# A change to a kernel

A Trainium2 kernel in raw Bass. Each change is traced through the code before it is run; then its result is given, and at the end why.

## The inputs

From the reference program:

~~~python
kernel_name = 'mk_gnn_ffn_d1_gnn_r32_b158f8'
~~~

The reference program's inputs, by name, type and shape:

~~~text
x: float32 [3125, 256]
src: int32 [50000]
dst: int32 [50000]
edge_weight: float32 [50000]
L0_gnn_w_nbr: float32 [256, 256]
L0_gnn_w_own: float32 [256, 256]
L0_gnn_bias: float32 [256]
L0_ffn_Wr: float32 [256, 8]
L0_ffn_br: float32 [8]
L0_ffn_ln_g: float32 [8, 256]
L0_ffn_ln_b: float32 [8, 256]
L0_ffn_W1: float32 [8, 256, 1024]
L0_ffn_b1: float32 [8, 1024]
L0_ffn_W2: float32 [8, 1024, 256]
L0_ffn_b2: float32 [8, 256]
~~~

## The kernel

This version passes the check below. Parts that the changes do not touch are left out, as marked.

~~~python
from contextlib import ExitStack
import concourse.bass as bass
from concourse import mybir
P = 128
F32 = mybir.dt.float32
I32 = mybir.dt.int32
U32 = mybir.dt.uint32
ALU = mybir.AluOpType
ACT = mybir.ActivationFunctionType
AX = mybir.AxisListType
ds = bass.ds
FRONT = 32
CG = 8
RING = 3
EPS = 1e-5
BUCKET = 4096
EDGES_A_ROW = 16
ROOT_SEED = float(0x5F3759DF - (3 << 23) - (1 << 31))
def gnn_moe(nc, x, src_t, dst_t, wgt_t, w_nbr, w_own, bias, Wr, br, W1x, W2, out):
    D = x.shape[1]
    NROW = x.shape[0]
    NT = NROW // P
    N = 3125
    NCH = src_t.shape[1]
    NG = NCH // CG
    E = br.shape[0]
    H = W2.shape[1] // E // D * P
    KD, KH = D // P, H // P
    WX = W1x.shape[1]
    AT_B1, AT_G, AT_B, AT_B2 = KD * H, KD * H + KH, KD * H + KH + KD, KD * H + KH + 2 * KD
    ROW = D + 2
    TG = 5
    NTG = NT // TG
    BY_ACT = 4
    NXG = 3
    SLOTS = RING * CG
    Q = 4
    NQ = SLOTS // Q
    LEAD = 6
    EARLY = 2 * (NT + 1 - LEAD)
    SURE = -(-2 * N // P)
    MT = (2 * N + E * (P - 1)) // P
    TRASH = NROW
    PAD_AT = E * BUCKET
    NW, NX, NY = 3, 4, 4
    assert NG == 2 * NT - 1 and KD == 2 and NT == TG * NTG and WX == AT_B2 + D
    assert FRONT + N <= NROW and NROW + P <= BUCKET and EARLY <= SURE
    def enough(a):
        return min((a + LEAD + 2) // 2, NT - 1)
    ctx = ExitStack()
    with ctx:
        def sb(name, cols, dt=F32, parts=P):
            return ctx.enter_context(nc.sbuf_tensor(name, [parts, cols], dt))
        def bank(name, n=1):
            return ctx.enter_context(nc.psum_tensor(name, [P, n, 512], F32))
        def sem(name):
            return ctx.enter_context(nc.semaphore(name))
        tab = nc.dram_tensor("tab", [NROW, D], F32).ap()
        sums = nc.dram_tensor("sums", [NROW, D], F32).ap()
        buckets = nc.dram_tensor("buckets", [PAD_AT + 2 * P, ROW], F32).ap()
        w2_sb = sb("w2_sb", E * KH * D)
        wx = sb("wx", NW * WX)
        xg_stage = [wx[:, k * TG * D:(k + 1) * TG * D] for k in range(NXG)]
        G = sb("G", SLOTS * D)
        S = sb("S", SLOTS * P)
# ... lines 66 to 85 left out
        eps_sb = sb("eps_sb", 1)
        pad = sb("pad", ROW)
        stat, mv = sb("stat", 2 * TG * 6), sb("mv", NT * 2)
        rstd, nmr_x = sb("rstd", NT), sb("nmr_x", NT)
# ... lines 90 to 100 left out
        masks, both = sb("masks", 2 * 2 * E), sb("both", 2 * E)
# ... lines 102 to 105 left out
        waiting, key, most, hot, at_e, at_f = (
            sb("waiting", E), sb("key", E), sb("most", 1), sb("hot_e", E), sb("at_e", E), sb("at_f", 1))
        tile_row, tile_e, tile_used = sb("tile_row", MT, I32), sb("tile_e", MT, I32), sb("tile_used", MT, I32)
        pad_f, pad_row = sb("pad_f", E), sb("pad_row", E, I32)
        xe, xe_t = sb("xe", NX * ROW), sb("xe_t", 2 * KD * P)
        y, y_idx = sb("y", NY * D), sb("y_idx", NY, I32)
# ... lines 112 to 115 left out
        ps_x = bank("ps_x")
# ... lines 117 to 131 left out
        s_ready, group_done, group_added = sem("s_ready"), sem("group_done"), sem("group_added")
        own_ready, own_tr, own_copied, nbr_done, x1_ready, x1_out = (
            sem("own_ready"), sem("own_tr"), sem("own_copied"), sem("nbr_done"), sem("x1_ready"), sem("x1_out"))
        z_ready, z_tr, z_copied, zn_scale, zn_ready = (
            sem("z_ready"), sem("z_tr"), sem("z_copied"), sem("zn_scale"), sem("zn_ready"))
        logit_done, logit_taken, masks_ready, gap_ready, th_ready = (
            sem("logit_done"), sem("logit_taken"), sem("masks_ready"), sem("gap_ready"), sem("th_ready"))
        rank_done, rank_taken, place_ready, in_bucket = (
            sem("rank_done"), sem("rank_taken"), sem("place_ready"), sem("in_bucket"))
        tile_ready, pads_ready, pads_out = sem("tile_ready"), sem("pads_ready"), sem("pads_out")
        trash_out = sem("trash_out")
        w_in = [sem(f"w_in{k}") for k in range(NW)]
# ... lines 144 to 147 left out
        xn_v = tab.rearrange("(g t p) d -> g p t d", g=NTG, p=P)
        def tiles_of(i):
            return (2 * (i - LEAD), 2 * (i - LEAD) + 1) if i >= LEAD else (None, None)
        block = ctx.enter_context(nc.Block())
        @block.sync
        def _(sp):
# ... lines 154 to 173 left out
            for k in range(NXG):
                sp.wait_ge(xn_out[k], 16 * len(range(k, NTG, NXG)))
            def store(t):
                sp.wait_ge(x1_ready, t + 1)
                if t:
                    sp.wait_ge(x1_out, 16 * t)
                sp.dma_start(out[t * P:(t + 1) * P, :], xs[:, t * D:(t + 1) * D]).then_inc(x1_out, 16)
            def weights(a):
                sp.wait_ge(tile_ready, a + 1)
                e = sp.value_load(tile_e[0:1, a:a + 1], min_val=0, max_val=E - 1)
                if a >= NW:
                    sp.wait_ge(m_yb, a - NW + 1)
                sp.dma_start(wx[:, a % NW * WX:(a % NW + 1) * WX], W1x[ds(e * P, P), :]).then_inc(w_in[a % NW], 16)
            def tokens(a):
                sp.wait_ge(tile_ready, a + 1)
                r = sp.value_load(tile_row[0:1, a:a + 1], min_val=0, max_val=PAD_AT - P)
                sp.wait_ge(in_bucket, 32 * (enough(a) + 1))
                if a > EARLY:
                    sp.wait_ge(pads_out, 16 * E)
                if a >= NX:
                    sp.wait_ge(m_y, a - NX + 1)
                sp.dma_start(xe[:, a % NX * ROW:(a % NX + 1) * ROW], buckets[ds(r, P), :]).then_inc(xe_in[a % NX], 16)
            for e in range(E):
                sp.dma_start(w2_sb[:, e * KH * D:(e + 1) * KH * D], W2[:, e * KH * D:(e + 1) * KH * D]
                             ).then_inc(w2_in, 16)
            sp.wait_ge(pool_step, 6)
            sp.dma_start(out[TRASH:TRASH + P, :], pad[:, 0:D]).then_inc(trash_out, 16)
            for i in range(NT + 1):
                if i >= 1:
                    store(i - 1)
                a, b = tiles_of(i + 1)
                if a is not None and b < EARLY:
                    weights(a)
                    tokens(a)
                    tokens(b)
                    weights(b)
            sp.wait_ge(pads_ready, 2)
            for e in range(E):
                r = sp.value_load(pad_row[0:1, e:e + 1], min_val=0, max_val=PAD_AT - P)
                sp.dma_start(buckets[ds(r, P), :], pad[:, :]).then_inc(pads_out, 16)
            for a in range(EARLY, SURE):
                weights(a)
                tokens(a)
            for a in range(SURE, MT):
                sp.wait_ge(tile_ready, a + 1)
                with sp.If(sp.value_load(tile_used[0:1, a:a + 1], min_val=0, max_val=1)):
                    weights(a)
                    tokens(a)
            sp.wait_ge(pads_out, 16 * E)
            sp.wait_ge(x1_out, 16 * NT)
            sp.wait_ge(trash_out, 16)
        @block.gpsimd
        def _(pool):
            for t, v in ((ident, 0.0), (lower, 1.0), (ones, 1.0), (eps_sb, EPS), (pad, 0.0), (so_far, 0.0)):
                pool.memset(t[:, :], v).then_inc(pool_step, 1)
            for k, v in enumerate((1.0, 64.0, 16.0, 4.0)):
                pool.memset(roots[:, k:k + 1], v).then_inc(consts_ready, 1)
            for k, v in enumerate((-0.5, 0.5)):
                pool.memset(halves[:, k:k + 1], v).then_inc(consts_ready, 1)
            pool.wait_ge(pool_step, 6)
            pool.affine_select(out=ident[:, :], in_=ident[:, :], compare_op=ALU.not_equal, fill=1.0, base=0,
# ... lines 235 to 237 left out
            def iota(to, pattern, base, by_row):
                pool.iota(to, pattern, base=base, channel_multiplier=by_row,
                          allow_small_or_imprecise_dtypes=True).then_inc(consts_ready, 1)
            iota(iota_f[:, :], [[1, P]], 0, 0)
            iota(rel_base[:, :], [[-(P // 2), NG], [0, CG]], FRONT, 0)
            iota(iota_e[:, :], [[0, 2], [1, E]], 0, 0)
            iota(bucket_at[:, :], [[BUCKET, E]], 0, 0)
            iota(node_id[:, :], [[P, NT]], 0, 1)
            iota(pid[:, :], [[1, 1]], 0, 1)
            iota(own_place_i[:, :], [[0, 2]], 0, 1)
            iota(trash_at[:, :], [[P, 2]], PAD_AT, 1)
            pool.iota(pad[:, D:D + 1], [[1, 1]], base=TRASH, channel_multiplier=1,
                      allow_small_or_imprecise_dtypes=True).then_inc(pads_ready, 1)
            def gather(to, at, done):
                pool.indirect_dma_start(out=to, out_offset=None, in_=tab,
                                        in_offset=bass.IndirectOffsetOnAxis(ap=at, axis=0)).then_inc(done, 16)
# ... lines 254 to 256 left out
            pool.wait_ge(bad_ready, 1)
            bad = pool.value_load(bad_i[0:1, 0:1], min_val=0, max_val=1)
            with pool.If(bad):
                with pool.Fori(0, NT) as w:
                    with pool.Fori(0, NG) as g:
                        pool.wait_ge(r_done, w * NG + g + 1)
                        pool.tensor_copy(r_stage[:, :], idx[:, ds(g * CG, CG)]).then_inc(r_staged, 1)
                        pool.wait_ge(r_staged, w * NG + g + 1)
                        pool.sem_inc(carried, 1)
                        for k in range(CG):
                            gather(G[:, k * D:(k + 1) * D], r_stage[:, k:k + 1], r_gathered[k])
                    pool.wait_ge(r_added, w * NG + NG + 1)
                    pool.sem_inc(carried, 1)
                    pool.dma_start(sums[ds(w * P, P), :], y[:, 0:D]).then_inc(r_out, 16)
                pool.wait_ge(r_out, 16 * NT)
                pool.wait_ge(r_tab, 1)
                pool.dma_start(tab, sums).then_inc(r_out, 16)
                pool.wait_ge(r_out, 16 * NT + 16)
                pool.sem_inc(carried, 1)
            def gathers(g):
                if g >= RING:
                    pool.wait_ge(group_done, g - RING + 1)
                for c in range(g * CG, (g + 1) * CG):
                    s = c % SLOTS
                    gather(G[:, s * D:(s + 1) * D], idx[:, c:c + 1], gathered[c // Q % NQ])
            def to_buckets(t):
                pool.wait_ge(place_ready, t + 1)
                pool.wait_ge(zn_ready, t + 1)
                if t:
                    pool.wait_ge(in_bucket, 32 * t)
                b = t % 2
                for k in range(2):
                    pool.indirect_dma_start(
                        out=buckets, out_offset=bass.IndirectOffsetOnAxis(ap=place_i[:, 2 * b + k:2 * b + k + 1], axis=0),
                        in_=zrow[:, (2 * b + k) * ROW:(2 * b + k + 1) * ROW], in_offset=None).then_inc(in_bucket, 16)
            def add_rows(a):
                pool.wait_ge(m_y, a + 1)
                if a:
                    pool.wait_ge(m_sum, 16 * a)
                pool.wait_ge(x1_out, 16 * (enough(a) + 1))
                if a > EARLY:
                    pool.wait_ge(trash_out, 16)
                k = a % NY
                pool.indirect_dma_start(
                    out=out, out_offset=bass.IndirectOffsetOnAxis(ap=y_idx[:, k:k + 1], axis=0),
                    in_=y[:, k * D:(k + 1) * D], in_offset=None, compute_op=ALU.add).then_inc(m_sum, 16)
            for i in range(NT + 1):
                if 2 * i < NG:
                    gathers(2 * i)
                if i >= 2:
                    to_buckets(i - 2)
                if 2 * i + 1 < NG:
                    gathers(2 * i + 1)
                a = tiles_of(i - 1)[0]
                if a is not None:
                    if a:
                        add_rows(a - 1)
                    add_rows(a)
            to_buckets(NT - 1)
            for a in range(EARLY - 3, SURE):
                add_rows(a)
            pool.wait_ge(m_sum, 16 * SURE)
            for a in range(SURE, MT):
                pool.wait_ge(tile_ready, a + 1)
                with pool.If(pool.value_load(tile_used[0:1, a:a + 1], min_val=0, max_val=1)):
                    add_rows(a)
                    pool.wait_ge(m_sum, 16 * a + 16)
                    pool.sem_inc(carried, 1)
        @block.vector
        def _(dve):
            steps = [0]
            def step(ins):
                ins.then_inc(dve_step, 1)
                steps[0] += 1
                return steps[0]
            def after(n):
                dve.wait_ge(dve_step, n)
            def row_stats(g):
                dve.wait_ge(x_in[g], 16)
                o = g % 2 * TG * 6
                for t in range(TG):
                    last = dve.bn_stats(stat[:, o + t * 6:o + t * 6 + 6],
                                        xs[:, (g * TG + t) * D:(g * TG + t + 1) * D])
                after(step(last))
                for t in range(TG):
                    last = dve.bn_aggr(mv[:, 2 * (g * TG + t):2 * (g * TG + t) + 2], stat[:, o + t * 6:o + t * 6 + 6])
                last.then_inc(var_ready, 1)
# ... lines 344 to 385 left out
            dve.wait_ge(bad_summed, 1)
            after(step(dve.tensor_scalar(bad_i[:, :], ps_x[:, 0, 0:1], 1.0, None, ALU.min)))
            dve.sem_inc(bad_ready, 1)
            dve.wait_ge(small_in, 5 * 16)
            dve.wait_ge(wgt_in, 16)
            bad = dve.value_load(bad_i[0:1, 0:1], min_val=0, max_val=1)
            with dve.If(bad):
                acc = y[:, 0:D]
                dve.memset(acc, 0.0).then_inc(r_clear, 1)
                dve.sem_inc(r_added, 1)
                with dve.Fori(0, NT) as w:
                    with dve.Fori(0, NG) as g:
                        dve.wait_ge(r_done, w * NG + g + 1)
                        dve.wait_ge(r_clear, w + 1)
                        for k in range(CG):
                            last = dve.tensor_scalar(S[:, k * P:(k + 1) * P], iota_f[:, :],
                                                     dst_row[:, ds(g * CG + k, 1)], wgt_sb[:, ds(g * CG + k, 1)],
                                                     ALU.is_equal, ALU.mult)
                        last.then_inc(r_s, 1)
                        dve.wait_ge(r_done, w * NG + g + 2)
                        dve.wait_ge(r_added, w * NG + g + 1)
                        dve.tensor_tensor(acc, acc, ps_x[:, 0, 0:D], ALU.add).then_inc(r_added, 1)
                    dve.wait_ge(r_out, 16 * w + 16)
# ... lines 409 to 432 left out
            def one_hot(g, k):
                c = g * CG + k
                if g >= NG:
                    return
                s = c % SLOTS
                if k == 0 and g >= RING:
                    dve.wait_ge(group_done, g - RING + 1)
                last = dve.tensor_scalar(S[:, s * P:(s + 1) * P], iota_f[:, :], rel[:, c:c + 1], wgt_sb[:, c:c + 1],
                                         ALU.is_equal, ALU.mult)
                if k == CG - 1:
                    last.then_inc(s_ready, 1)
            def add_group(g):
                t, odd = g // 2, g % 2
                dve.wait_ge(group_done, g + 1)
                if g:
                    dve.wait_ge(group_added, g)
                if odd and t >= 2:
                    dve.wait_ge(nbr_done, t - 1)
                half = P // 2
                ps = ps_agg[:, odd, 0:KD * P].rearrange("p (k n) -> p k n", k=KD)
                old = agg_v[:, t % 3, :, odd * half:(odd + 1) * half]
                new = agg_v[:, (t + odd) % 3, :, (1 - odd) * half:(2 - odd) * half]
                if g:
                    dve.tensor_tensor(old, old, ps[:, :, 0:half], ALU.add)
                else:
                    dve.tensor_copy(old, ps[:, :, 0:half])
                dve.tensor_copy(new, ps[:, :, half:P]).then_inc(group_added, 1)
            def inverse_root(var, k, n, hots):
# ... lines 461 to 472 left out
                for j in range(3):
# ... lines 474 to 477 left out
                    after(n)
                    to = r[:, j + 2:j + 3] if j < 2 else r[:, 5:6]
                    n = step(dve.scalar_tensor_tensor(out=to, in0=r[:, 4:5], scalar=-3.0, in1=r[:, j + 1:j + 2],
                                                      op0=ALU.add, op1=ALU.mult))
                return r[:, 5:6], n
            def with_bias(t):
                dve.wait_ge(own_ready, t + 1)
                return step(dve.tensor_tensor(xs[:, t * D:(t + 1) * D], xs[:, t * D:(t + 1) * D], bias_sb[:, :], ALU.add))
            def x1_and_z(t, n):
                at = xs[:, t * D:(t + 1) * D]
                after(n)
                dve.wait_ge(nbr_done, t + 1)
                dve.tensor_tensor(at, at, ps_x[:, 0, 0:D], ALU.add).then_inc(x1_ready, 1)
                dve.wait_ge(x1_ready, t + 1)
                after(step(dve.bn_stats(st1[:, :], at)))
                n = step(dve.bn_aggr(mv1[:, :], st1[:, :]))
                rs, n = inverse_root(mv1[:, 1:2], 0, n, NG)
                after(n)
                if t:
                    dve.wait_ge(z_tr, t)
                    dve.wait_ge(zn_ready, t)
                dve.tensor_scalar(z[:, :], at, mv1[:, 0:1], rs, ALU.subtract, ALU.mult).then_inc(z_ready, 1)
            def zn_scale_of(t, hots):
                dve.wait_ge(z_ready, t + 1)
                n = step(dve.bn_stats(st2[:, :], z[:, :]))
                one_hot(hots, 0)
                after(n)
                n = step(dve.bn_aggr(mv2[:, :], st2[:, :]))
                rs, n = inverse_root(mv2[:, 1:2], 1, n, hots)
                one_hot(hots, 6)
                one_hot(hots, 7)
                after(n)
                dve.scalar_tensor_tensor(out=nmr[:, :], in0=mv2[:, 0:1], scalar=-1.0, in1=rs, op0=ALU.mult, op1=ALU.mult
                                         ).then_inc(zn_scale, 1)
            def route(t, hots):
                edge = {0: 0, NT - 1: 1}.get(t)
                m = masks[:, t % 2 * 2 * E:(t % 2 + 1) * 2 * E]
                m_v = m.rearrange("p (k e) -> p k e", k=2)
                bo = both[:, t % 2 * E:(t % 2 + 1) * E]
                dve.wait_ge(logit_done, t + 1)
                n = step(dve.tensor_tensor(lg[:, :], ps_l, br_sb[:, :], ALU.add))
                one_hot(hots, 0)
                after(n)
                n = step(dve.max(m8[:, :], lg[:, :]))
                one_hot(hots, 1)
                after(n)
                n = step(dve.max_index(i8[:, :], m8[:, :], lg[:, :]))
                dve.tensor_tensor(gap[:, :], m8[:, 1:2], m8[:, 0:1], ALU.subtract).then_inc(gap_ready, 1)
                one_hot(hots, 2)
                after(n)
                n = step(dve.tensor_copy(i_f[:, :], i8[:, 0:2]))
                one_hot(hots, 3)
                after(n)
                n = step(dve.tensor_tensor(m_v, iota_e[:, :].rearrange("p (k e) -> p k e", k=2),
                                           i_f[:, :].rearrange("p (k a) -> p k a", a=1).to_broadcast([P, 2, E]),
                                           ALU.is_equal))
                one_hot(hots, 4)
                after(n)
                if edge is not None:
                    after(step(dve.tensor_scalar(m, m, inner[:, edge:edge + 1], None, ALU.mult)))
                n = step(dve.tensor_tensor(bo, m[:, 0:E], m[:, E:2 * E], ALU.add))
                one_hot(hots, 5)
                after(n)
                dve.tensor_tensor(so_far[:, (t + 1) * E:(t + 2) * E], so_far[:, t * E:(t + 1) * E], bo, ALU.add
                                  ).then_inc(masks_ready, 1)
                one_hot(hots, 6)
                one_hot(hots, 7)
            def places(t):
                edge = {0: 0, NT - 1: 1}.get(t)
                b = t % 2
                m_v = masks[:, b * 2 * E:(b + 1) * 2 * E].rearrange("p (k e) -> p k e", k=2)
                dve.wait_ge(rank_done, t + 1)
                n = step(dve.tensor_tensor(place[:, :], ps_r[:, 0:E], bucket_at[:, :], ALU.add))
                dve.tensor_tensor(waiting[0:1, :], ps_r[0:1, E:2 * E], bucket_key[0:1, :], ALU.add).then_inc(rank_taken, 1)
                after(n)
                n = step(dve.tensor_tensor(placed[:, :].rearrange("p (k e) -> p k e", k=2), m_v,
                                           place[:, :].rearrange("p (a e) -> p a e", a=1).to_broadcast([P, 2, E]),
                                           ALU.mult))
                if t >= 2:
                    dve.wait_ge(in_bucket, 32 * (t - 1))
                dve.tensor_copy(zrow_v[:, b, :, D:D + 1], node_id[:, t:t + 1].rearrange("p (k a) -> p k a", a=1)
                                .to_broadcast([P, 2, 1]))
                dve.wait_ge(th_ready, t + 1)
                dve.tensor_scalar(zrow_v[:, b, :, D + 1], halves[:, :], th[:, :], 0.5, ALU.mult, ALU.add)
                after(n)
                n = step(dve.tensor_reduce(place_f[:, :], placed[:, :].rearrange("p (k e) -> p k e", k=2), AX.X, ALU.add))
                after(n)
                if edge is not None:
                    after(step(dve.tensor_tensor(place_f[:, :], place_f[:, :], trash_row[:, 2 * edge:2 * edge + 2], ALU.add)))
                dve.tensor_copy(place_i[:, 2 * b:2 * b + 2], place_f[:, :]).then_inc(place_ready, 1)
            def next_tile(a):
                n = step(dve.tensor_tensor(key[0:1, :], waiting[0:1, :], next_row[0:1, :], ALU.subtract))
                after(n)
                n = step(dve.tensor_reduce(most[0:1, :], key[0:1, :], AX.X, ALU.max))
                after(n)
                n = step(dve.tensor_scalar(hot[0:1, :], key[0:1, :], most[0:1, :], None, ALU.is_equal))
                if a >= SURE:
                    dve.tensor_scalar(tile_used[0:1, a:a + 1], most[0:1, :], 1.0, None, ALU.is_ge)
                after(n)
                n = step(dve.tensor_tensor(at_e[0:1, :], hot[0:1, :], next_row[0:1, :], ALU.mult))
                after(n)
                m = step(dve.tensor_reduce(at_f[0:1, :], at_e[0:1, :], AX.X, ALU.add))
                n = step(dve.scalar_tensor_tensor(out=next_row[0:1, :], in0=hot[0:1, :], scalar=float(P),
                                                  in1=next_row[0:1, :], op0=ALU.mult, op1=ALU.add))
                after(m)
                m = step(dve.tensor_copy(tile_row[0:1, a:a + 1], at_f[0:1, :]))
                after(m)
                dve.tensor_scalar(tile_e[0:1, a:a + 1], tile_row[0:1, a:a + 1], 12, None, ALU.arith_shift_right
                                  ).then_inc(tile_ready, 1)
                after(n)
            def rows_back(a):
                k, w = a % NY, a % NW
                at, back = y[:, k * D:(k + 1) * D], xe[:, a % NX * ROW:(a % NX + 1) * ROW]
                dve.wait_ge(m_o, a + 1)
                if a >= NY:
                    dve.wait_ge(m_sum, 16 * (a - NY + 1))
                dve.tensor_tensor(at, ps_o[:, 0, 0:D], wx[:, w * WX + AT_B2:(w + 1) * WX], ALU.add).then_inc(m_yb, 1)
                dve.tensor_copy(y_idx[:, k:k + 1], back[:, D:D + 1])
                dve.wait_ge(m_yb, a + 1)
                dve.tensor_scalar(at, at, back[:, D + 1:D + 2], None, ALU.mult).then_inc(m_y, 1)
            for g in range(2):
                for k in range(CG):
                    one_hot(g, k)
            for i in range(NT + 1):
                a = tiles_of(i)[0]
                if i >= 1:
                    zn_scale_of(i - 1, 2 * i + 2 if i < NT else NG)
                else:
                    for k in range(CG):
                        one_hot(2, k)
                if 2 * i < NG:
                    add_group(2 * i)
                if a:
                    rows_back(a - 1)
                if i >= 1:
                    route(i - 1, 2 * i + 3)
                    places(i - 1)
                    if i == NT:
                        break
                    na, nb = tiles_of(i + 1)
                    if na is not None:
                        next_tile(na)
                        next_tile(nb)
                else:
                    for k in range(CG):
                        one_hot(3, k)
                if 2 * i + 1 < NG:
                    add_group(2 * i + 1)
                n = with_bias(i)
                if a is not None:
                    rows_back(a)
                x1_and_z(i, n)
            n = step(dve.tensor_tensor(pad_f[0:1, :], waiting[0:1, :], bucket_key[0:1, :], ALU.subtract))
            after(n)
            n = step(dve.tensor_tensor(pad_f[0:1, :], pad_f[0:1, :], bucket_at[0:1, :], ALU.add))
            after(n)
            dve.tensor_copy(pad_row[0:1, :], pad_f[0:1, :]).then_inc(pads_ready, 1)
            for a in range(EARLY, EARLY + 3):
                next_tile(a)
            rows_back(EARLY - 2)
            rows_back(EARLY - 1)
            for a in range(EARLY + 3, MT):
                next_tile(a)
            for a in range(EARLY, SURE):
                rows_back(a)
            for a in range(SURE, MT):
                dve.wait_ge(tile_ready, a + 1)
                with dve.If(dve.value_load(tile_used[0:1, a:a + 1], min_val=0, max_val=1)):
                    rows_back(a)
        @block.scalar
        def _(act):
            act.wait_ge(pool_step, 6)
            act.activation(vs[:, 0:1], eps_sb[:, :], ACT.Sqrt)
            def std(g):
                act.wait_ge(var_ready, g + 1)
                v = mv[:, 2 * g * TG:2 * (g + 1) * TG]
                act.activation(rstd[:, g * TG:(g + 1) * TG], v[:, 1:2 * TG:2], ACT.Sqrt, bias=eps_sb[:, :]
                               ).then_inc(std_ready, 1)
            std(0)
            for g in range(NTG):
                if g + 1 < NTG:
                    std(g + 1)
                act.wait_ge(rstd_ready, g + 1)
                if g >= NXG:
                    act.wait_ge(xn_out[g % NXG], 16 * (g // NXG))
                for t in range(BY_ACT):
# ... lines 664 to 667 left out
            act.activation(th[:, :], eps_sb[:, :], ACT.Gelu)
            def own_rows(t):
                if t >= 2:
                    act.wait_ge(own_tr, t - 1)
                act.activation(xn_t[:, t % 2 * D:(t % 2 + 1) * D], xs[:, t * D:(t + 1) * D], ACT.Identity,
                               bias=nmr_x[:, t:t + 1], scale=rstd[:, t:t + 1]).then_inc(own_ready, 1)
            def own_copy(t):
                act.wait_ge(own_tr, t + 1)
                if t:
                    act.wait_ge(nbr_done, t)
                act.activation(own_t[:, :], ps_z[:, 0, 0:KD * P], ACT.Copy).then_inc(own_copied, 1)
            def z_copy(t):
                act.wait_ge(z_tr, t + 1)
                if t:
                    act.wait_ge(logit_done, t)
                act.activation(z_t[:, :], ps_z[:, 0, KD * P:2 * KD * P], ACT.Copy).then_inc(z_copied, 1)
            def zn_of(t):
                act.wait_ge(zn_scale, t + 1)
                if t >= 2:
                    act.wait_ge(in_bucket, 32 * (t - 1))
                for k in range(2):
                    last = act.activation(zrow_v[:, t % 2, k, 0:D], z[:, :], ACT.Identity, bias=nmr[:, :],
                                          scale=root[:, 8 + 5:8 + 6])
                last.then_inc(zn_ready, 1)
            def share(t):
                act.wait_ge(gap_ready, t + 1)
                if t:
                    act.wait_ge(place_ready, t)
                act.activation(th[:, :], gap[:, :], ACT.Tanh, scale=0.5).then_inc(th_ready, 1)
            def scaled(a):
                w, k = a % NW, a % 2
                act.wait_ge(m_tr, a + 1)
                act.wait_ge(w_in[w], 16 * (a // NW + 1))
                if a >= 2:
                    act.wait_ge(m_h, 2 * (a - 1))
                for d in range(KD):
                    last = act.activation(xe_t[:, (k * KD + d) * P:(k * KD + d + 1) * P], ps_t[:, 0, d * P:(d + 1) * P],
                                          ACT.Identity, bias=wx[:, w * WX + AT_B + d:w * WX + AT_B + d + 1],
                                          scale=wx[:, w * WX + AT_G + d:w * WX + AT_G + d + 1])
                last.then_inc(m_xt, 1)
            def gelu(a):
                w, k = a % NW, a % 2
                if a >= 2:
                    act.wait_ge(m_o, a - 1)
                for j in range(KH):
                    if j % 4 == 0:
                        act.wait_ge(m_h, 2 * a + j // 4 + 1)
                    act.activation(hid_t[:, (k * KH + j) * P:(k * KH + j + 1) * P],
                                   ps_h[:, j // 4, j % 4 * P:(j % 4 + 1) * P], ACT.Gelu,
                                   bias=wx[:, w * WX + AT_B1 + j:w * WX + AT_B1 + j + 1]).then_inc(m_g, 1)
            own_rows(0)
            for i in range(NT + 1):
                a, b = tiles_of(i)
                if a is not None:
                    scaled(a)
                if i >= 1:
                    z_copy(i - 1)
                    zn_of(i - 1)
                if a is not None:
                    gelu(a)
                    scaled(b)
                if i < NT:
                    own_copy(i)
                if i + 1 < NT:
                    own_rows(i + 1)
                if i >= 1:
                    share(i - 1)
                if a is not None:
                    gelu(b)
            for a in range(EARLY, SURE):
                scaled(a)
                gelu(a)
            for a in range(SURE, MT):
                act.wait_ge(tile_ready, a + 1)
                with act.If(act.value_load(tile_used[0:1, a:a + 1], min_val=0, max_val=1)):
                    scaled(a)
                    gelu(a)
        @block.tensor
        def _(pe):
            pe.wait_ge(edge_tables, 1)
            pe.wait_ge(pool_step, 6)
            pe.wait_ge(consts_ready, 16)
            pe.matmul(ps_x[:, 0, 0:1], ones[:, :], n_bad[:, 1:2], start=True, stop=True).then_inc(bad_summed, 1)
            pe.wait_ge(small_in, 5 * 16)
            pe.wait_ge(bad_ready, 1)
            bad = pe.value_load(bad_i[0:1, 0:1], min_val=0, max_val=1)
            with pe.If(bad):
                pe.sem_inc(r_done, 1)
                with pe.Fori(0, NT) as w:
                    with pe.Fori(0, NG) as g:
                        for k in range(CG):
                            pe.wait_ge(r_gathered[k], w * (16 * NG) + g * 16 + 16)
                            if k == 0:
                                pe.wait_ge(r_s, w * NG + g + 1)
                                pe.wait_ge(r_added, w * NG + g + 1)
                            last = pe.matmul(ps_x[:, 0, 0:D], S[:, k * P:(k + 1) * P], G[:, k * D:(k + 1) * D],
                                             start=(k == 0), stop=(k == CG - 1))
                        last.then_inc(r_done, 1)
                pe.wait_ge(r_added, NT * NG + 1)
                pe.sem_inc(carried, 1)
            def group(g):
                for k in range(CG):
                    c = g * CG + k
                    s = c % SLOTS
                    if c % Q == 0:
                        pe.wait_ge(gathered[c // Q % NQ], 16 * Q * (c // SLOTS + 1))
                    if k == 0:
                        pe.wait_ge(s_ready, g + 1)
                        if g >= 2:
                            pe.wait_ge(group_added, g - 1)
                    for d in range(KD):
                        last = pe.matmul(ps_agg[:, g % 2, d * P:(d + 1) * P], G[:, s * D + d * P:s * D + (d + 1) * P],
                                         S[:, s * P:(s + 1) * P], start=(k == 0 and d == 0),
                                         stop=(k == CG - 1), skip_group_check=True)
                last.then_inc(group_done, 1)
            def own_transpose(t):
                pe.wait_ge(own_ready, t + 1)
                if t:
                    pe.wait_ge(z_copied, t)
                for d in range(KD):
                    last = pe.transpose(ps_z[:, 0, d * P:(d + 1) * P],
                                        xn_t[:, t % 2 * D + d * P:t % 2 * D + (d + 1) * P], ident[:, :])
                last.then_inc(own_tr, 1)
            def products(t):
                pe.wait_ge(own_copied, t + 1)
                pe.wait_ge(group_added, min(2 * t + 2, NG))
                if t:
                    pe.wait_ge(x1_ready, t)
                    pe.wait_ge(rank_taken, t)
                for d in range(KD):
                    pe.matmul(ps_x[:, 0, 0:D], own_t[:, d * P:(d + 1) * P], wown_sb[:, d * D:(d + 1) * D],
                              start=(d == 0), stop=False)
                for d in range(KD):
                    last = pe.matmul(ps_x[:, 0, 0:D], agg_v[:, t % 3, d, :], wnbr_sb[:, d * D:(d + 1) * D],
                                     start=False, stop=(d == KD - 1))
                last.then_inc(nbr_done, 1)
            def z_transpose(t):
                pe.wait_ge(z_ready, t + 1)
                pe.wait_ge(own_copied, t + 1)
                for d in range(KD):
                    last = pe.transpose(ps_z[:, 0, (KD + d) * P:(KD + d + 1) * P], z[:, d * P:(d + 1) * P], ident[:, :])
                last.then_inc(z_tr, 1)
            def logits(t):
                pe.wait_ge(z_copied, t + 1)
                if t:
                    pe.wait_ge(masks_ready, t)
                for d in range(KD):
                    last = pe.matmul(ps_l, z_t[:, d * P:(d + 1) * P], wr_sb[:, d * E:(d + 1) * E],
                                     start=(d == 0), stop=(d == KD - 1))
                last.then_inc(logit_done, 1)
            def ranks(t):
                pe.wait_ge(masks_ready, t + 1)
                if t:
                    pe.wait_ge(rank_taken, t)
                pe.matmul(ps_r, ones[:, :], so_far[:, t * E:(t + 2) * E], start=True, stop=False)
                pe.matmul(ps_r[:, 0:E], lower[:, :], both[:, t % 2 * E:(t % 2 + 1) * E], start=False, stop=True
                          ).then_inc(rank_done, 1)
            def rows_t(a):
                k = a % NX
                pe.wait_ge(xe_in[k], 16 * (a // NX + 1))
                if a:
                    pe.wait_ge(m_xt, a)
                for d in range(KD):
                    last = pe.transpose(ps_t[:, 0, d * P:(d + 1) * P], xe[:, k * ROW + d * P:k * ROW + (d + 1) * P],
                                        ident[:, :])
                last.then_inc(m_tr, 1)
            def layer1(a):
                w, k = a % NW, a % 2
                pe.wait_ge(w_in[w], 16 * (a // NW + 1))
                pe.wait_ge(m_xt, a + 1)
                for j in range(KH):
                    if a and j % 4 == 0:
                        pe.wait_ge(m_g, KH * (a - 1) + j + 4)
                    for d in range(KD):
                        at = w * WX + d * H + j * P
                        last = pe.matmul(ps_h[:, j // 4, j % 4 * P:(j % 4 + 1) * P], wx[:, at:at + P],
                                         xe_t[:, (k * KD + d) * P:(k * KD + d + 1) * P],
                                         start=(d == 0), stop=(d == KD - 1))
                    if j % 4 == 3:
                        last.then_inc(m_h, 1)
            def layer2(a):
                k = a % 2
                pe.wait_ge(tile_ready, a + 1)
                e = pe.value_load(tile_e[0:1, a:a + 1], min_val=0, max_val=E - 1)
                if a:
                    pe.wait_ge(m_yb, a)
                else:
                    pe.wait_ge(w2_in, 16 * E)
                for j in range(KH):
                    pe.wait_ge(m_g, KH * a + j + 1)
                    last = pe.matmul(ps_o[:, 0, 0:D], hid_t[:, (k * KH + j) * P:(k * KH + j + 1) * P],
                                     w2_sb[:, ds(e * (KH * D) + j * D, D)], start=(j == 0), stop=(j == KH - 1))
                last.then_inc(m_o, 1)
            for i in range(NT + 1):
                a, b = tiles_of(i)
                if 2 * i < NG:
                    group(2 * i)
                if a is not None:
                    rows_t(a)
                if i >= 1:
                    z_transpose(i - 1)
                if a:
                    layer2(a - 1)
                if i >= 1:
                    logits(i - 1)
                if a is not None:
                    layer1(a)
                    rows_t(b)
                if i < NT:
                    own_transpose(i)
                if i >= 1:
                    ranks(i - 1)
                if 2 * i + 1 < NG:
                    group(2 * i + 1)
                if a is not None:
                    layer2(a)
                if i < NT:
                    products(i)
                if a is not None:
                    layer1(b)
            for a in range(EARLY, SURE):
                rows_t(a)
                layer2(a - 1)
                layer1(a)
            layer2(SURE - 1)
            for a in range(SURE, MT):
                pe.wait_ge(tile_ready, a + 1)
                with pe.If(pe.value_load(tile_used[0:1, a:a + 1], min_val=0, max_val=1)):
                    rows_t(a)
                    layer1(a)
                    layer2(a)
def kernel(x, src, dst, edge_weight, L0_gnn_w_nbr, L0_gnn_w_own, L0_gnn_bias, L0_ffn_Wr, L0_ffn_br, L0_ffn_ln_g,
           L0_ffn_ln_b, L0_ffn_W1, L0_ffn_b1, L0_ffn_W2, L0_ffn_b2):
    import numpy as np
    import concourse.bacc as bacc
    from concourse.bass_utils import run_bass_kernel_spmd
    n, d = x.shape
    rows = -(-(n + FRONT) // P) * P
    edges = -(-len(src) // (CG * P)) * (CG * P)
    experts, _, hidden = L0_ffn_W1.shape
    def chunks(v, mode="constant"):
        return np.ascontiguousarray(np.pad(np.asarray(v), (0, edges - len(v)), mode=mode).reshape(-1, P).T)
    def columns(v):
        return np.asarray(v).reshape(experts, -1, P).transpose(0, 2, 1)
    arrays = {
        "x": np.pad(np.asarray(x), ((FRONT, rows - n - FRONT), (0, 0))),
        "src_t": chunks(src), "dst_t": chunks(dst, "edge"), "wgt_t": chunks(edge_weight),
        "w_nbr": np.asarray(L0_gnn_w_nbr), "w_own": np.asarray(L0_gnn_w_own), "bias": np.asarray(L0_gnn_bias),
# ... lines 916 to 925 left out
    args = [nc.dram_tensor(k, v.shape, mybir.dt.from_np(v.dtype), kind="ExternalInput").ap()
            for k, v in arrays.items()]
    out = nc.dram_tensor("out", (rows + P, d), F32, kind="ExternalOutput").ap()
# ... lines 929 to 932 left out
~~~

## The check

Each version is built for the chip and then run in the instruction-level simulator with its race detector on. The run must end, and the outputs must be finite and agree with the reference within bounds. A version can fail by a data race, a semaphore race, a deadlock, NaN or inf, wrong values, a read of memory that it has not written, or a refusal by the build. The simulator fills memory that was never written with NaN and refuses most reads of bytes that still belong to an earlier tile.

## Change 1, to the kernel above

~~~diff
--- before.py
+++ after.py
@@ -38,6 +38,7 @@
     NQ = SLOTS // Q
     LEAD = 6
     EARLY = 2 * (NT + 1 - LEAD)
+    FIRST = EARLY - 4
     SURE = -(-2 * N // P)
     MT = (2 * N + E * (P - 1)) // P
     TRASH = NROW
@@ -198,20 +199,22 @@
                              ).then_inc(w2_in, 16)
             sp.wait_ge(pool_step, 6)
             sp.dma_start(out[TRASH:TRASH + P, :], pad[:, 0:D]).then_inc(trash_out, 16)
-            for i in range(NT + 1):
+            for i in range(NT - 1):
                 if i >= 1:
                     store(i - 1)
                 a, b = tiles_of(i + 1)
-                if a is not None and b < EARLY:
+                if a is not None:
                     weights(a)
+                    weights(b)
                     tokens(a)
                     tokens(b)
-                    weights(b)
-            sp.wait_ge(pads_ready, 2)
-            for e in range(E):
-                r = sp.value_load(pad_row[0:1, e:e + 1], min_val=0, max_val=PAD_AT - P)
-                sp.dma_start(buckets[ds(r, P), :], pad[:, :]).then_inc(pads_out, 16)
-            for a in range(EARLY, SURE):
+            store(NT - 2)
+            store(NT - 1)
+            weights(FIRST + 2)
+            weights(FIRST + 3)
+            tokens(FIRST + 2)
+            tokens(FIRST + 3)
+            for a in range(FIRST + 4, SURE):
                 weights(a)
                 tokens(a)
             for a in range(SURE, MT):
@@ -300,20 +303,26 @@
                 pool.indirect_dma_start(
                     out=out, out_offset=bass.IndirectOffsetOnAxis(ap=y_idx[:, k:k + 1], axis=0),
                     in_=y[:, k * D:(k + 1) * D], in_offset=None, compute_op=ALU.add).then_inc(m_sum, 16)
-            for i in range(NT + 1):
-                if 2 * i < NG:
-                    gathers(2 * i)
-                if i >= 2:
-                    to_buckets(i - 2)
-                if 2 * i + 1 < NG:
-                    gathers(2 * i + 1)
-                a = tiles_of(i - 1)[0]
+            for i in range(NT - 1):
+                a, b = tiles_of(i - 1)
+                gathers(2 * i)
                 if a is not None:
-                    if a:
-                        add_rows(a - 1)
                     add_rows(a)
+                gathers(2 * i + 1)
+                if i >= 1:
+                    to_buckets(i - 1)
+                if b is not None:
+                    add_rows(b)
+            gathers(NG - 1)
+            add_rows(FIRST - 2)
+            to_buckets(NT - 2)
+            add_rows(FIRST - 1)
             to_buckets(NT - 1)
-            for a in range(EARLY - 3, SURE):
+            pool.wait_ge(pads_ready, 2)
+            for e in range(E):
+                r = pool.value_load(pad_row[0:1, e:e + 1], min_val=0, max_val=PAD_AT - P)
+                pool.dma_start(buckets[ds(r, P), :], pad[:, :]).then_inc(pads_out, 16)
+            for a in range(FIRST, SURE):
                 add_rows(a)
             pool.wait_ge(m_sum, 16 * SURE)
             for a in range(SURE, MT):
@@ -598,22 +607,19 @@
             for g in range(2):
                 for k in range(CG):
                     one_hot(g, k)
-            for i in range(NT + 1):
+            for i in range(NT - 1):
                 a = tiles_of(i)[0]
                 if i >= 1:
-                    zn_scale_of(i - 1, 2 * i + 2 if i < NT else NG)
+                    zn_scale_of(i - 1, 2 * i + 2)
                 else:
                     for k in range(CG):
                         one_hot(2, k)
-                if 2 * i < NG:
-                    add_group(2 * i)
+                add_group(2 * i)
                 if a:
                     rows_back(a - 1)
                 if i >= 1:
                     route(i - 1, 2 * i + 3)
                     places(i - 1)
-                    if i == NT:
-                        break
                     na, nb = tiles_of(i + 1)
                     if na is not None:
                         next_tile(na)
@@ -621,25 +627,35 @@
                 else:
                     for k in range(CG):
                         one_hot(3, k)
-                if 2 * i + 1 < NG:
-                    add_group(2 * i + 1)
+                add_group(2 * i + 1)
                 n = with_bias(i)
                 if a is not None:
                     rows_back(a)
                 x1_and_z(i, n)
+            zn_scale_of(NT - 2, NG)
+            n = with_bias(NT - 1)
+            add_group(NG - 1)
+            x1_and_z(NT - 1, n)
+            rows_back(FIRST - 1)
+            route(NT - 2, NG)
+            zn_scale_of(NT - 1, NG)
+            places(NT - 2)
+            next_tile(FIRST + 2)
+            next_tile(FIRST + 3)
+            route(NT - 1, NG)
+            rows_back(FIRST)
+            places(NT - 1)
             n = step(dve.tensor_tensor(pad_f[0:1, :], waiting[0:1, :], bucket_key[0:1, :], ALU.subtract))
             after(n)
             n = step(dve.tensor_tensor(pad_f[0:1, :], pad_f[0:1, :], bucket_at[0:1, :], ALU.add))
             after(n)
             dve.tensor_copy(pad_row[0:1, :], pad_f[0:1, :]).then_inc(pads_ready, 1)
-            for a in range(EARLY, EARLY + 3):
+            for a in range(EARLY, EARLY + 4):
                 next_tile(a)
-            rows_back(EARLY - 2)
-            rows_back(EARLY - 1)
-            for a in range(EARLY + 3, MT):
-                next_tile(a)
-            for a in range(EARLY, SURE):
+            for a in range(FIRST + 1, SURE):
                 rows_back(a)
+                for b in range(EARLY + 4 + 2 * (a - FIRST - 1), min(EARLY + 6 + 2 * (a - FIRST - 1), MT)):
+                    next_tile(b)
             for a in range(SURE, MT):
                 dve.wait_ge(tile_ready, a + 1)
                 with dve.If(dve.value_load(tile_used[0:1, a:a + 1], min_val=0, max_val=1)):
@@ -716,7 +732,7 @@
                                    ps_h[:, j // 4, j % 4 * P:(j % 4 + 1) * P], ACT.Gelu,
                                    bias=wx[:, w * WX + AT_B1 + j:w * WX + AT_B1 + j + 1]).then_inc(m_g, 1)
             own_rows(0)
-            for i in range(NT + 1):
+            for i in range(NT - 1):
                 a, b = tiles_of(i)
                 if a is not None:
                     scaled(a)
@@ -726,15 +742,24 @@
                 if a is not None:
                     gelu(a)
                     scaled(b)
-                if i < NT:
-                    own_copy(i)
-                if i + 1 < NT:
-                    own_rows(i + 1)
+                own_copy(i)
+                own_rows(i + 1)
                 if i >= 1:
                     share(i - 1)
                 if a is not None:
                     gelu(b)
-            for a in range(EARLY, SURE):
+            z_copy(NT - 2)
+            own_copy(NT - 1)
+            zn_of(NT - 2)
+            scaled(FIRST)
+            share(NT - 2)
+            gelu(FIRST)
+            z_copy(NT - 1)
+            zn_of(NT - 1)
+            scaled(FIRST + 1)
+            share(NT - 1)
+            gelu(FIRST + 1)
+            for a in range(FIRST + 2, SURE):
                 scaled(a)
                 gelu(a)
             for a in range(SURE, MT):
@@ -788,12 +813,12 @@
                     last = pe.transpose(ps_z[:, 0, d * P:(d + 1) * P],
                                         xn_t[:, t % 2 * D + d * P:t % 2 * D + (d + 1) * P], ident[:, :])
                 last.then_inc(own_tr, 1)
-            def products(t):
+            def products(t, ranked):
                 pe.wait_ge(own_copied, t + 1)
                 pe.wait_ge(group_added, min(2 * t + 2, NG))
                 if t:
                     pe.wait_ge(x1_ready, t)
-                    pe.wait_ge(rank_taken, t)
+                    pe.wait_ge(rank_taken, ranked)
                 for d in range(KD):
                     pe.matmul(ps_x[:, 0, 0:D], own_t[:, d * P:(d + 1) * P], wown_sb[:, d * D:(d + 1) * D],
                               start=(d == 0), stop=False)
@@ -858,10 +883,9 @@
                     last = pe.matmul(ps_o[:, 0, 0:D], hid_t[:, (k * KH + j) * P:(k * KH + j + 1) * P],
                                      w2_sb[:, ds(e * (KH * D) + j * D, D)], start=(j == 0), stop=(j == KH - 1))
                 last.then_inc(m_o, 1)
-            for i in range(NT + 1):
+            for i in range(NT - 1):
                 a, b = tiles_of(i)
-                if 2 * i < NG:
-                    group(2 * i)
+                group(2 * i)
                 if a is not None:
                     rows_t(a)
                 if i >= 1:
@@ -873,19 +897,32 @@
                 if a is not None:
                     layer1(a)
                     rows_t(b)
-                if i < NT:
-                    own_transpose(i)
+                own_transpose(i)
                 if i >= 1:
                     ranks(i - 1)
-                if 2 * i + 1 < NG:
-                    group(2 * i + 1)
+                group(2 * i + 1)
                 if a is not None:
                     layer2(a)
-                if i < NT:
-                    products(i)
+                products(i, i)
                 if a is not None:
                     layer1(b)
-            for a in range(EARLY, SURE):
+            z_transpose(NT - 2)
+            own_transpose(NT - 1)
+            group(NG - 1)
+            products(NT - 1, NT - 2)
+            layer2(FIRST - 1)
+            pe.wait_ge(x1_ready, NT)
+            logits(NT - 2)
+            rows_t(FIRST)
+            layer1(FIRST)
+            ranks(NT - 2)
+            z_transpose(NT - 1)
+            logits(NT - 1)
+            layer2(FIRST)
+            ranks(NT - 1)
+            rows_t(FIRST + 1)
+            layer1(FIRST + 1)
+            for a in range(FIRST + 2, SURE):
                 rows_t(a)
                 layer2(a - 1)
                 layer1(a)
~~~

### Trace

1. Hunks, in order.
- `FIRST = EARLY - 4`: NT=25, NG=49, EARLY=40, SURE=49, so FIRST=36. With E=8, MT=56.
- SP: loop to NT-2; both `weights` before both `tokens`; tail of stores and tiles 38, 39; pad writes removed.
- Pool: `to_buckets(i-1)` moves one trip earlier; `add_rows` reordered; pad DMAs now here (`pads_ready`, `pads_out`, `buckets`).
- DVE: loop to 23, then a hand-written tail; `next_tile` interleaved with `rows_back`.
- ACT: the same kind of tail.
- PE: `products(t, ranked)`, an unrolled tail, and a new `pe.wait_ge(x1_ready, NT)`. Touches ps_x, ps_z, ps_l, ps_r, ps_t, ps_h, ps_o, ps_agg.

2. SP loop, can `weights(b)` before `tokens(a)` block? At i=5, tiles 0 and 1 need no `m_yb`. At i=15, a=20: `weights(21)` waits `m_yb` >= 19, so rows_back(18), and DVE trip 15 does that as `rows_back(a)`. PE needs tile 20 only in trip 16. At i=23, `weights(37)` needs rows_back(34), also in trip 23. No cycle.

3. Pool loop. At i=15: gathers(30), add_rows(16), gathers(31), to_buckets(14), add_rows(17). add_rows(16) needs rows_back(16), from DVE trip 14. to_buckets(14) needs places(14), which needs ranks(14); PE issues that before group(31), and both gathers are already queued. add_rows(17) needs rows_back(17), early in DVE trip 15. The y slot of rows_back(18) needs `m_sum` >= 16*15, so add_rows(14), from pool trip 14. tokens(20) waits `in_bucket` for 15 tiles, met by to_buckets(14). Trip 1 runs to_buckets(0) with no earlier `in_bucket` wait. These close.

4. Pads on Pool. `pool.wait_ge(pads_ready, 2)` needs both Pool's own iota and DVE's `pad_row` copy, so pad and pad_row are written before use. Rows start at each bucket's final count, disjoint from scattered rows. Tiles up to 40 are full, since 6250 - 128*40 = 1130 exceeds 8*127; `if a > EARLY` guards the rest. SP waits for the full 16*E. In SP's wait for tile 41, Pool reaches the pads after to_buckets(24), and nothing before them needs tile 41. Closed.

5. Tile tables. next_tile(38) and (39) follow places(23), matching enough(38)=enough(39)=23. Tiles 40 to 43 follow places(24). The loop from a=37 makes 44, 45, then two per trip, reaching 55 at a=42. rows_back(44) is far later than tile 44. No starvation.

6. Tail deadlock walk. PE: z_transpose(23), own_transpose(24) (needs z_copy(23)), group(48), products(24) with rank_taken >= 23, given by places(22). ACT: z_copy(23), own_copy(24), zn_of(23). DVE: x1_and_z(24) gets nbr_done 25 and zn_ready 24. rows_back(35) has layer2(35). logits(23) frees route(23); share(23) has gap_ready 24; rows_t(36) and layer1(36) have tokens(36). z_copy(24) follows gelu(36), then logits(24), layer2(36), rows_back(36). ranks(24) precedes rows_t(37), scaled(37), share(24), which frees places(24). No cycle.

7. SBUF reuse in the tail. route(24) overwrites gap; places(23) has already waited `th_ready, t + 1` = 24, so share(23) is done. th is held by `place_ready, t`. masks and both alternate on t%2. z and nmr are protected by `zn_ready, t` = 24 in x1_and_z(24). ps_z: own_transpose(24) waits z_copied 24 and z_transpose(24) waits own_copied 25. All ordered.

8. Where are ps_l and ps_r? Their definition lines are left out. The visible banks are ps_x 1, ps_agg 2, ps_z 1, ps_t 1, ps_o 1, ps_h 2 (`m_h, 2 * a`, four blocks per bank): eight, if each is one bank as indexed. So the two small outputs share banks. products waits `rank_taken` although it never writes ps_r, which puts ps_r in ps_x's bank. The new `pe.wait_ge(x1_ready, NT)` right before logits(23) points to ps_l being there too. ps_z is full, and ps_t and ps_o would already collide in the old order. ps_agg's second bank is not excluded by the old order, but would leave that new wait without purpose.

9. Does anything keep logits(t) off that bank while DVE reads ps_r of t-1? Before, products(t) waited `rank_taken, t` and stood ahead of logits(t). Now products(24, 23) waits only for 23, so logits(24) needs rank_taken 24 from elsewhere. Its own waits are `z_copied` 25 and `masks_ready` 24. z_copied 25 comes from z_copy(24), behind share(23) and gelu(36), none of which waits on places(23). z_transpose(24) waits z_ready 25, from before route(23). Only `ranks(24)` waits rank_taken 24, and it comes after logits(24).

10. On DVE, masks_ready 24 is followed by the whole of zn_scale_of(24), and only then by `ps_r[:, 0:E]` and `ps_r[0:1, E:2 * E]` in places(23). Meanwhile PE runs ranks(23), z_transpose(24), and logits(24) once ACT copies. So PE writes to ps_l and DVE reads of ps_r are unordered. The Trainium skill's PSUM page says two engines on one bank and quadrant collide even at disjoint columns, so different columns do not help.

11. Other PSUM pairs: logits(23) against x1's read of ps_x is closed by the new wait; ranks(23) and ranks(24) against ps_l reads by masks_ready; layer2(36) against ps_o by `m_yb, a`. These hold.

12. Weighing: no deadlock, stale buffer or wrong tile appears. The one open pair is PE logits(24) against DVE places(23) in the bank inferred for both. The forecast is a PSUM bank conflict, with the unseen bank layout as the main uncertainty.

Verdict before the run: it fails with a data race (chance of passing: 29 in 100).

### Result

The version failed with a data race.

~~~text
PsumBankConflict: PSUM bank conflict (core 0): PE WRITE(ps_x) and the earlier DVE READ(ps_x) both use PSUM bank 6, partitions 0-31, and nothing orders them: the earlier instruction is DVE instruction #1991 and engine PE is only synchronized with DVE instructions through #1977.
Prior Instruction I-8117 : DVE TensorTensor out=[dt.float32@waiting_set:[[8, 1], [1, 8]]] in=[dt.float32@ps_x_set+280:[[512, 1], [1, 8]], dt.float32@bucket_key_set:[[8, 1], [1, 8]]] op=AluOpType.add  update:S[rank_taken]++1
Current Instruction I-15281 :  PE Matmult wait:S[masks_ready]>=24 out=[dt.float32@ps_x_set+256:[[512, 128], [1, 8]]] in=[dt.float32@wr_sb_set:[[16, 128], [1, 8]], dt.float32@z_t_set:[[256, 128], [1, 128]]] start_tensor_calc=True stop_tensor_calc=False tile_size=(128, 128) tile_position=(0, 0) 
~~~

## Trying a fix

Steps 9 and 10 found it: the `masks_ready` >= 24 matmul at `ps_x_set+256` is `logits(24)`, and DVE #1991, reading `ps_x_set+280`, is in `places(23)`. PE must wait for `rank_taken` 24 before `logits(NT - 1)`; restoring 24 in `products(24)` would deadlock, since `places(23)` follows it.

~~~diff
--- before.py
+++ after.py
@@ -918,4 +918,5 @@
             ranks(NT - 2)
             z_transpose(NT - 1)
+            pe.wait_ge(rank_taken, NT - 1)
             logits(NT - 1)
             layer2(FIRST)
~~~

`rank_taken` reaches 24 on the second `ps_r` read of `places(23)`, so both reads precede the new matmul. That read needs `ranks(23)`, `route(23)` and `zn_scale_of(24)`, all fed by PE work before the wait, and it stands ahead of the `th_ready` wait, so no cycle forms. Every awaited count is reached. The remaining risk is a fault in the rewritten tail that the bank conflict hid; tracing the slots of y, xe, wx and ps_z shows none. Chance of passing: 88 in 100.

The patched version passed the check.

The run confirms that one wait before `logits(NT - 1)` clears the bank conflict and hides no second fault in this check; the patched version was not run on a chip. The patch cures the fault, because PE now really waits for the reads. It gives up overlap: `logits(24)`, and `layer2(36)` behind it on PE, can no longer start before the reads of `places(23)`.

## Why change 1 failed

Two engines' accesses to one PSUM bank and quadrant must be ordered, disjoint columns included: the message reports the missing order, and the Trainium skill's PSUM page gives the rule.

In the passing kernel `products(t)` waited `rank_taken, t` and stood before `logits(t)` on PE, so that wait protected the later matmul too.

On a chip, overlap would raise `PSUM_COLLISION` and can corrupt the read, hence the ranks. Whether the timings meet is not run.

The trace in hindsight. Steps 9 and 10 decided it.

Step 8 inferred the banks from left-out definitions; the message settles it, as both accesses lie in `ps_x_set`. It also confirms eight experts through the width [1, 8].

To carry over. When a change weakens a wait such as `rank_taken` in one function, check every later instruction on that engine that relied on it; in PSUM that includes accesses to other columns of the same bank.
